# A change to a kernel

A Trainium2 kernel in Tile for eight cores. Each change is traced through the code before it is run; then its result is given, and at the end why.

## The inputs

From the reference program:

~~~python
kernel_name = 'mk_audio_tower_d1_tok_audfeat256_r4_3b5fea'
~~~

The reference program's inputs, by name, type and shape, before any split over the cores:

~~~text
x: bfloat16 [4, 750, 128]
L0_tok_kernel: bfloat16 [3, 128, 64]
L0_tok_bias: bfloat16 [64]
L0_tok_beta: bfloat16 [64]
L0_tok_moving_mean: bfloat16 [64]
L0_tok_moving_var: bfloat16 [64]
L0_attn_Wqkv: bfloat16 [64, 1536]
L0_attn_bqkv: bfloat16 [1536]
L0_attn_W0: bfloat16 [512, 64]
L0_attn_b0: bfloat16 [64]
L0_ffn_w1s: bfloat16 [255, 64]
L0_ffn_b1s: bfloat16 [255]
L0_ffn_w2s: bfloat16 [255, 64, 64]
L0_ffn_b2s: bfloat16 [255, 64]
~~~

## The kernel

This version passes the check below.

~~~python
import numpy as np
import ml_dtypes
import concourse.bass as bass
from concourse import mybir
F32 = mybir.dt.float32
BF16 = mybir.dt.bfloat16
F16 = mybir.dt.float16
ALU = mybir.AluOpType
ACTF = mybir.ActivationFunctionType
AX = mybir.AxisListType
HALF = 374
KT = 125
TT = 126
H = 8
D = 64
def input_shard_spec():
    return {}
def _consts():
    a = np.zeros((128, 256), np.float32)
    for col in range(256):
        j = col if col < 127 else col - 1
        if col == 127:
            a[127, col] = -1.0
            continue
        rights = 0
        while j > 0:
            parent = (j - 1) // 2
            right = j == 2 * parent + 2
            a[parent, col] = 1.0 if right else -1.0
            rights += int(right)
            j = parent
        a[127, col] = -float(rights)
    sel = np.zeros((128, 4, 8), np.float32)
    for two in range(2):
        for p in range(4):
            sel[64 * two:64 * two + 64, p, 2 * p + two] = 1.0
    return np.concatenate([np.eye(128, dtype=np.float32), a, sel.reshape(128, 32)], 1).astype(ml_dtypes.bfloat16)
def kernel(tc, ins, outs):
    nc = tc.nc
    V, S, G, T, SP = nc.vector, nc.scalar, nc.gpsimd, nc.tensor, nc.sync
    out = outs[0]
    const_d = nc.inline_tensor(_consts(), name="const_c")
    pid = nc.partition_id()
    c7 = pid // 7
    b = pid // 2
    def sv(v, lo, hi):
        return v.with_bounds(min_val=lo, max_val=hi)
    row_q = sv(b * 249 + (b // 3) * 3, 0, 750)
    row_k = sv((pid * HALF + 2992) // 3 + (pid // 4) * 2 + 2, 999, 1874)
    row_v = sv((pid * HALF + 5984) // 3 + ((pid + 6) // 8) * 2 + 4 - c7, 1998, 2872)
    row_o = sv(pid * HALF + b * 2, 0, 2624)
    q_off = sv(2 - b % 3, 0, 2)
    k_off = sv(2 - (pid * 2 + 1) % 3, 0, 2)
    v_off = sv(4 - (pid * 2 + 2) % 3 - c7 * 3, 0, 4)
    d_off = sv((pid % 2) * HALF + 2, 2, 376)
    x = ins["x"][:, :, :].rearrange("b n c -> (b n) c")
    def two_blocks(name, width):
        ap = ins[name][:]
        return bass.AP(ap.tensor, ap.offset, [[width, 128], [127 * width, 2], [1, width]])
    with (
        tc.sbuf_pool(name="w", bufs=1) as W,
        tc.sbuf_pool(name="work", bufs=2) as K,
        tc.psum_pool(name="big", bufs=3) as PB,
        tc.psum_pool(name="small", bufs=2) as PS,
    ):
        const = W.tile([128, 416], BF16, name="const")
        ident = const[:, 0:128]
        tree = const[:, 128:384]
        xq = W.tile([128, 2, 128], BF16, name="xq")
        xk = W.tile([128, 128], BF16, name="xk")
        xv = W.tile([128, 128], BF16, name="xv")
        xo = W.tile([128, 384], BF16, name="xo")
        kern = W.tile([128, 3, D], BF16, name="kern")
        wq = W.tile([65, 1536], BF16, name="wq")
        bn = W.tile([128, 4, D], BF16, name="bn")
        b0 = W.tile([128, D], BF16, name="b0")
        w0 = W.tile([128, 4, 2, D], BF16, name="w0")
        w1 = W.tile([128, 2, 65], BF16, name="w1")
        w2 = W.tile([128, 2, 4096], BF16, name="w2")
        b2 = W.tile([128, 2, D], BF16, name="b2")
        S.dma_start(out=const[:], in_=const_d[:, :])
        S.dma_start(out=kern[:], in_=ins["L0_tok_kernel"].rearrange("k c o -> c k o"))
        S.dma_start(out=bn[:, 0, :], in_=ins["L0_tok_moving_var"][None, :].to_broadcast([128, D]))
        SP.dma_start(out=xq[:126, :, :], in_=x[bass.ds(row_q, 252), :].rearrange("(g p) c -> p g c", p=126))
        SP.dma_start(out=xk[:, :], in_=x[bass.ds(row_k, 128), :])
        for i, n in ((1, "L0_tok_bias"), (2, "L0_tok_moving_mean"), (3, "L0_tok_beta")):
            S.dma_start(out=bn[:, i, :], in_=ins[n][None, :].to_broadcast([128, D]))
        G.dma_start(out=wq[:64, :], in_=ins["L0_attn_Wqkv"][:, :])
        G.dma_start(out=wq[64:65, :], in_=ins["L0_attn_bqkv"][None, :])
        SP.dma_start(out=xv[:, :], in_=x[bass.ds(row_v, 128), :])
        G.memset(xo[96:128, 128:384], 0.0)
        SP.dma_start(out=xo[0:125, :], in_=x[bass.ds(row_o, 375), :].rearrange("(p c) n -> p (c n)", c=3))
        SP.dma_start(out=xo[125:126, 0:128], in_=x[bass.ds(row_o + 375, 1), :])
        G.memset(w0[0:64, :, 1, :], 0.0)
        G.memset(w0[64:128, :, 0, :], 0.0)
        w0v = ins["L0_attn_W0"].rearrange("(d p two) o -> two d p o", p=4, two=2)
        for two in range(2):
            SP.dma_start(out=w0[64 * two:64 * two + 64, :, two, :], in_=w0v[two])
        SP.dma_start(out=b0[:], in_=ins["L0_attn_b0"][None, :].to_broadcast([128, D]))
        SP.dma_start(out=w1[:, :, 0:64], in_=two_blocks("L0_ffn_w1s", 64))
        SP.dma_start(out=w1[:, :, 64:65], in_=two_blocks("L0_ffn_b1s", 1))
        SP.dma_start(out=b2[:], in_=two_blocks("L0_ffn_b2s", 64))
        w2f = ins["L0_ffn_w2s"].rearrange("n d o -> n (d o)")
        for part in range(2):
            for blk in range(2):
                SP.dma_start(out=w2[:, blk, 2048 * part:2048 * part + 2048], in_=w2f[127 * blk:127 * blk + 128, 2048 * part:2048 * part + 2048])
        S.preload_act_table(ACTF.Sqrt)
        eps = W.tile([128, 2], F32, name="eps")
        G.memset(eps[:, 0:1], 1e-3)
        G.memset(eps[:, 1:2], 1e-5)
        mhalf = W.tile([128, 1], F32, name="mhalf")
        G.memset(mhalf[:], -0.5)
        lnT = W.tile([65, 4, 128], F16, name="lnT")
        G.memset(lnT[64:65, :, :], 1.0)
        z2T = [W.tile([65, n, KT], F16, name=f"z2T{n}") for n in (2, 1)]
        for t in z2T:
            G.memset(t[64:65, :, :], 1.0)
        qT = W.tile([128, 4, 768], F16, name="qT")
        G.memset(qT[:, :, 744:768], 0.0)
        kT = W.tile([128, 4, 384], F16, name="kT")
        vT = W.tile([128, 4, 384], F16, name="vT")
        G.memset(vT[:, :, 372:384], 0.0)
        xsO = W.tile([128, 3, TT], BF16, name="xsO")
        mine = W.tile([128, 3, D], BF16, name="mine")
        G.memset(mine[96:128, :, :], 0.0)
        ident16 = W.tile([128, 128], F16, name="ident16")
        G.tensor_copy(ident16[:], ident)
        sel = W.tile([128, 4, 8], F32, name="sel")
        G.tensor_copy(sel[:], const[:, 384:416].rearrange("q (p h) -> q p h", p=4))
        ident8 = W.tile([8, 8], F32, name="ident8")
        G.tensor_copy(ident8[:], const[0:8, 0:8])
        ks = W.tile([128, 3, D], BF16, name="ks")
        V.tensor_scalar(ks[:], kern[:], 0.0, 0.5, ALU.is_ge, ALU.subtract)
        inv4 = W.tile([128, D], F32, name="inv4")
        shift = W.tile([128, D], F32, name="shift")
        shift_b0 = W.tile([128, D], F32, name="shift_b0")
        std = W.tile([128, D], F32, name="std")
        S.activation(std[:], bn[:, 0, :], ACTF.Sqrt, bias=eps[:, 0:1])
        V.reciprocal(std[:], std[:])
        V.tensor_scalar(inv4[:], std[:], 4.0, None, ALU.mult)
        G.tensor_tensor(shift[:], bn[:, 1, :], bn[:, 2, :], ALU.subtract)
        G.tensor_tensor(shift[:], shift[:], std[:], ALU.mult)
        G.tensor_tensor(shift[:], shift[:], bn[:, 3, :], ALU.add)
        xsA = W.tile([128, 508], BF16, name="xsA")
        tp = PB.tile([128, 508], BF16, name="tp", tag="b")
        T.transpose(tp[:, 0:126], xq[:126, 0, :], ident[:126, :126])
        T.transpose(tp[:, 126:252], xq[:126, 1, :], ident[:126, :126])
        V.tensor_scalar(xsA[:, 0:252], tp[:, 0:252], 0.0, 0.5, ALU.is_ge, ALU.subtract)
        tp2 = PB.tile([128, 256], BF16, name="tp2", tag="b")
        T.transpose(tp2[:, 0:128], xk[:, :], ident)
        T.transpose(tp2[:, 128:256], xv[:, :], ident)
        V.tensor_scalar(xsA[:, 252:508], tp2[:], 0.0, 0.5, ALU.is_ge, ALU.subtract)
        starts = (0, 125, 252, 380)
        cv = PB.tile([128, 4, D], F32, name="cv", tag="b")
        for i in range(4):
            for k in range(3):
                T.matmul(cv[:TT, i, :], lhsT=xsA[:, starts[i] + k:starts[i] + k + TT], rhs=ks[:, k, :], start=k == 0, stop=k == 2)
        hA = W.tile([128, 4, D], F32, name="hA")
        ln = W.tile([128, 4, D], F16, name="ln")
        st = W.tile([128, 4, 6], F32, name="st")
        mv = W.tile([128, 4, 2], F32, name="mv")
        rs = W.tile([128, 4], F32, name="rs")
        nmr = W.tile([128, 4], F32, name="nmr")
        V.tensor_tensor(hA[:TT], cv[:TT], inv4[:TT, None, :].to_broadcast([TT, 4, D]), ALU.mult)
        V.tensor_tensor(hA[:TT], hA[:TT], shift[:TT, None, :].to_broadcast([TT, 4, D]), ALU.add)
        for i in range(4):
            V.bn_stats(st[:TT, i, :], hA[:TT, i, :])
        for i in range(4):
            V.bn_aggr(mv[:TT, i, :], st[:TT, i, :])
        S.activation(rs[:TT], mv[:TT, :, 1], ACTF.Sqrt, bias=eps[:TT, 1:2])
        V.reciprocal(rs[:TT], rs[:TT])
        S.preload_act_table(ACTF.Exp)
        V.scalar_tensor_tensor(nmr[:TT], mv[:TT, :, 0], -1.0, rs[:TT], ALU.mult, ALU.mult)
        for i in range(4):
            if i % 2 == 0:
                V.tensor_scalar(ln[:TT, i, :], hA[:TT, i, :], mv[:TT, i, 0:1], rs[:TT, i:i + 1], ALU.subtract, ALU.mult)
            else:
                S.activation(ln[:TT, i, :], hA[:TT, i, :], ACTF.Identity, bias=nmr[:TT, i:i + 1], scale=rs[:TT, i:i + 1])
        lp = PB.tile([64, 4, 128], F16, name="lp", tag="b")
        for i in (0, 1, 2, 3):
            T.transpose(lp[:, i, :TT], ln[:TT, i, :], ident16[:TT, :TT])
        V.tensor_copy(lnT[:64, :, :TT], lp[:, :, :TT])
        wr = W.tile([65, 3, 512], BF16, name="wr")
        for c in range(3):
            dst = wr[:, c, :].rearrange("j (h d) -> j d h", h=8)
            src = wq[:, c * 512:c * 512 + 512].rearrange("j (d h) -> j d h", h=8)
            if c == 0:
                G.tensor_copy(dst, src)
            else:
                S.copy(dst, src)
        def interleaved(t, p, off, n):
            return t[:, p, bass.ds(off, 3 * n)].rearrange("p (t c) -> p c t", c=3)
        def qk_proj(p):
            qp = PB.tile([128, 2, 512], F32, name="qp", tag="b")
            for c in range(3):
                T.matmul(qp[:, c // 2, (c % 2) * 250:(c % 2) * 250 + 250], lhsT=wr[:, c, 128 * p:128 * p + 128], rhs=lnT[:, 0:2, :125], start=True, stop=True)
            kp = PS.tile([128, 3, TT], F32, name="kp", tag="s")
            for c in range(3):
                T.matmul(kp[:, c, :], lhsT=wr[:, c, 128 * p:128 * p + 128], rhs=lnT[:, 2, :TT], start=True, stop=True)
            qdst = interleaved(qT, p, q_off, 250)
            V.tensor_scalar(qdst[:, 0:2, :], qp[:, 0, 0:500].rearrange("p (c t) -> p c t", c=2), 0.125, None, ALU.mult)
            S.mul(qdst[:, 2, :], qp[:, 1, 0:250], 0.125)
            S.copy(interleaved(kT, p, k_off, TT), kp[:])
        def v_proj(p):
            vp = PS.tile([128, 3, TT], F32, name="vp", tag="s")
            for c in range(3):
                T.matmul(vp[:, c, :], lhsT=wr[:, c, 128 * p:128 * p + 128], rhs=lnT[:, 3, :TT], start=True, stop=True)
            S.copy(interleaved(vT, p, v_off, TT), vp[:])
        hb = W.tile([128, 3, D], F32, name="hb")
        def own_tokens():
            G.tensor_tensor(shift_b0[:], shift[:], b0[:], ALU.add)
            op = PS.tile([128, 3, 128], BF16, name="op", tag="s")
            for c in range(3):
                T.transpose(op[:, c, :TT], xo[:TT, 128 * c:128 * c + 128], ident[:TT, :TT])
            V.tensor_scalar(xsO[:], op[:, :, :TT], 0.0, 0.5, ALU.is_ge, ALU.subtract)
            oc = PS.tile([128, 3, D], F32, name="oc", tag="s")
            for c in range(3):
                for k in range(3):
                    m, cc = (c + k) // 3, (c + k) % 3
                    T.matmul(oc[:KT, c, :], lhsT=xsO[:, cc, m:m + KT], rhs=ks[:, k, :], start=k == 0, stop=k == 2)
            V.tensor_tensor(hb[:KT], oc[:KT], inv4[:KT, None, :].to_broadcast([KT, 3, D]), ALU.mult)
            G.tensor_tensor(hb[:KT], hb[:KT], shift_b0[:KT, None, :].to_broadcast([KT, 3, D]), ALU.add)
        w1T = W.tile([65, 2, 128], BF16, name="w1T")
        def tree_weights():
            wp = PS.tile([65, 2, 128], BF16, name="wp", tag="s")
            for blk in range(2):
                T.transpose(wp[:, blk, :], w1[:, blk, :], ident)
            S.copy(w1T[:], wp[:])
            G.memset(w1T[:64, 0, 127:128], 0.0)
            G.memset(w1T[64:65, 0, 127:128], 1.0)
        Gt = [W.tile([128, H, D], F16, name=f"G{c}") for c in range(3)]
        nm = [W.tile([128, H], F32, name=f"nm{c}") for c in range(3)]
        sm = [W.tile([128, H], F32, name=f"sm{c}") for c in range(3)]
        dg = [W.tile([128, H], F32, name=f"dg{c}") for c in range(3)]
        def g_tile(c):
            gp = PS.tile([128, 512], F32, name="gp", tag="s")
            for p in range(4):
                T.matmul(gp[:KT, 128 * p:128 * p + 128], lhsT=vT[:, p, 4 + c:4 + c + 373:3], rhs=w0[:, p, :, :].rearrange("q t o -> q (t o)"), start=True, stop=True)
            S.copy(Gt[c][:KT].rearrange("p h o -> p (h o)"), gp[:KT, :])
        def attn_pair(c, p):
            sps = [PB.tile([128, 2, 512], F32, name="sp", tag="b") for _ in range(2)]
            for s in range(2):
                for two in range(2):
                    p0 = 64 * two
                    T.matmul(sps[two][:KT, s, :374], lhsT=kT[p0:p0 + 64, p, 2 + c:2 + c + 373:3], rhs=qT[p0:p0 + 64, p, 2 + 374 * s:376 + 374 * s], start=True, stop=True)
            for two in range(2):
                h = 2 * p + two
                V.tensor_reduce(nm[c][:KT, h:h + 1], sps[two][:KT, :, :374], axis=AX.XY, op=ALU.max, negate=True)
                junk = K.tile([128, 2, 374], BF16, name="junk")
                S.activation(junk[:KT], sps[two][:KT, :, :374], ACTF.Exp, bias=nm[c][:KT, h:h + 1], accum_out=sm[c][:KT, h:h + 1])
        def diag(c):
            prod = K.tile([128, 4, KT], F32, name="prod")
            qd = qT[:, :, bass.ds(d_off + c, 375)].rearrange("p h (t c) -> p h t c", c=3)[:, :, :, 0]
            G.tensor_tensor(prod[:], kT[:, :, 2 + c:2 + c + 373:3], qd, ALU.mult)
            dp = PS.tile([8, 128], F32, name="dp", tag="s")
            for p in range(4):
                T.matmul(dp[:, :KT], lhsT=sel[:, p, :], rhs=prod[:, p, :], start=p == 0, stop=p == 3)
            dT = K.tile([8, 128], F32, name="dT")
            S.copy(dT[:, :KT], dp[:, :KT])
            dq = PS.tile([128, H], F32, name="dq", tag="s")
            T.transpose(dq[:KT, :], dT[:, :KT], ident8[:])
            S.copy(dg[c][:KT], dq[:KT, :])
        aw = [W.tile([128, H], F32, name=f"aw{c}") for c in range(3)]
        h2 = [W.tile([128, D], F32, name=f"h2_{c}") for c in range(3)]
        z2 = [W.tile([128, D], F16, name=f"z2_{c}") for c in range(3)]
        def weigh(c, lo, hi):
            e = K.tile([128, H], F32, name="e")
            r = K.tile([128, H], F32, name="r")
            V.tensor_tensor(e[:KT, lo:hi], dg[c][:KT, lo:hi], nm[c][:KT, lo:hi], ALU.add)
            S.activation(e[:KT, lo:hi], e[:KT, lo:hi], ACTF.Exp)
            V.reciprocal(r[:KT, lo:hi], sm[c][:KT, lo:hi])
            V.tensor_tensor(aw[c][:KT, lo:hi], e[:KT, lo:hi], r[:KT, lo:hi], ALU.mult)
        def mix_pe(c):
            hp = PS.tile([128, D], F32, name="hp", tag="s")
            for h in range(H):
                dm = K.tile([128, KT], F16, name="dm")
                G.tensor_scalar(dm[:KT, :], ident16[:KT, :KT], aw[c][:KT, h:h + 1], None, ALU.mult)
                T.matmul(hp[:KT, :], lhsT=dm[:KT, :], rhs=Gt[c][:KT, h, :], start=h == 0, stop=h == H - 1)
            V.tensor_tensor(h2[c][:KT], hp[:KT, :], hb[:KT, c, :], ALU.add)
        def mix_dve(c, lo, hi):
            for h in range(lo, hi):
                V.scalar_tensor_tensor(h2[c][:KT], Gt[c][:KT, h, :], aw[c][:KT, h:h + 1], hb[:KT, c, :] if h == 0 else h2[c][:KT], ALU.mult, ALU.add)
        def norm2(c, zt):
            st2 = K.tile([128, 6], F32, name="st2")
            mv2 = K.tile([128, 2], F32, name="mv2")
            rs2 = K.tile([128, 1], F32, name="rs2")
            V.bn_stats(st2[:KT], h2[c][:KT])
            V.bn_aggr(mv2[:KT], st2[:KT])
            V.tensor_scalar(rs2[:KT], mv2[:KT, 1:2], 1e-5, None, ALU.add)
            G.tensor_tensor(rs2[:KT], rs2[:KT], mhalf[:KT], ALU.pow)
            V.tensor_scalar(z2[c][:KT], h2[c][:KT], mv2[:KT, 0:1], rs2[:KT], ALU.subtract, ALU.mult)
            zp = PS.tile([64, 128], F16, name="zp", tag="s")
            T.transpose(zp[:, :KT], z2[c][:KT, :], ident16[:KT, :KT])
            V.tensor_copy(zt, zp[:, :KT])
        def paths(n, zt):
            lg = PS.tile([128, 2, n], F32, name="lg", tag="s")
            for blk in range(2):
                T.matmul(lg[:, blk, :], lhsT=w1T[:, blk, :], rhs=zt, start=True, stop=True)
            g = K.tile([128, n], BF16, name=f"g{n}")
            V.tensor_scalar(g[:], lg[:, 0, :], 0.0, None, ALU.is_gt)
            al = K.tile([128, 2, n], F32, name=f"al{n}")
            S.activation(al[:], lg[:], ACTF.Abs)
            S.activation(al[:], al[:], ACTF.Gelu)
            cp = PS.tile([128, 2, n], F32, name="cp", tag="s")
            for blk in range(2):
                T.matmul(cp[:, blk, :], lhsT=tree[:, 128 * blk:128 * blk + 128], rhs=g[:], start=True, stop=True)
            pw = W.tile([128, 2, n], BF16, name=f"pw{n}")
            V.scalar_tensor_tensor(pw[:], cp[:], -0.5, al[:], ALU.is_ge, ALU.mult)
            return pw
        def leaf(c, pw, col, by_act):
            acc = PS.tile([128, D], F32, name="acc", tag="s")
            for blk in range(2):
                T.matmul(acc[:KT, :], lhsT=pw[:, blk, col:col + KT], rhs=b2[:, blk, :], start=blk == 0, stop=False)
            for q in range(4):
                we = PB.tile([128, 2, 512], F32, name="we", tag="b")
                for s in range(2):
                    for blk in range(2):
                        T.matmul(we[:KT, s, :], lhsT=pw[:, blk, col:col + KT], rhs=w2[:, blk, 1024 * q + 512 * s:1024 * q + 512 * s + 512], start=blk == 0, stop=blk == 1)
                for s in range(2):
                    zz = K.tile([128, 8, D], BF16, name="zz", bufs=4)
                    src = we[:KT, s, :].rearrange("p (d o) -> p d o", d=8)
                    d0 = 16 * q + 8 * s
                    xb = z2[c][:KT, d0:d0 + 8, None].to_broadcast([KT, 8, D])
                    if 2 * q + s in by_act:
                        ev = K.tile([128, 8, D], BF16, name="ev", bufs=3)
                        S.copy(ev[:KT], src)
                        G.tensor_tensor(zz[:KT], ev[:KT], xb, ALU.mult)
                    else:
                        V.tensor_tensor(zz[:KT], src, xb, ALU.mult)
                    for dd in range(8):
                        T.matmul(acc[:KT, :], lhsT=ident[:KT, :KT], rhs=zz[:KT, dd, :], start=False, stop=q == 3 and s == 1 and dd == 7)
            V.tensor_tensor(mine[:KT, c, :], acc[:KT, :], h2[c][:KT], ALU.add)
        of = out[:, :, :].rearrange("b n o -> (b n) o")
        every = W.tile([128, 8, 3 * D], BF16, name="every")
        grp = [list(range(8))]
        for p in range(4):
            qk_proj(p)
            attn_pair(0, p)
            if p == 1:
                own_tokens()
            if p == 2:
                tree_weights()
        for p in range(4):
            v_proj(p)
        diag(0)
        g_tile(0)
        for p in range(4):
            attn_pair(1, p)
            if p == 0:
                weigh(0, 0, 8)
                mix_pe(0)
                norm2(0, z2T[0][:64, 0, :])
        diag(1)
        g_tile(1)
        diag(2)
        g_tile(2)
        for p in range(4):
            attn_pair(2, p)
            if p == 0:
                weigh(1, 0, 8)
                mix_pe(1)
                norm2(1, z2T[0][:64, 1, :])
            if p == 2:
                weigh(2, 0, 4)
                mix_dve(2, 0, 4)
        weigh(2, 4, 8)
        mix_dve(2, 4, 8)
        norm2(2, z2T[1][:64, 0, :])
        pwa = paths(2 * KT, z2T[0][:, :, :].rearrange("p a b -> p (a b)"))
        pwb = paths(KT, z2T[1][:, 0, :])
        leaf(0, pwa, 0, (1, 4, 7))
        leaf(1, pwa, KT, (1, 4, 7))
        leaf(2, pwb, 0, (1, 4))
        with tc.collective(replica_groups=grp, shared_outs=[every[:]], sems=1) as cc:
            (recv,) = cc.sems
            cc.remote_dma_broadcast_einops(every[:], mine[:].rearrange("p c o -> p (c o)"), remote_sem=recv, repeat="R p f -> S p R f")
            cc.wait_inc(recv, 16, acquire=[every[:]])
        main = of.rearrange("(r n) o -> r n o", r=8)
        SP.dma_start(out=main[:, 0:372, :].rearrange("r (p c) o -> p r (c o)", c=3), in_=every[0:124, :, :])
        S.dma_start(out=main[:, 372:374, :].rearrange("r (p c) o -> p r (c o)", c=2), in_=every[124:125, :, 0:128])
~~~

## The check

Each version is built for the chip and then run in the instruction-level simulator with its race detector on. The run must end, and the outputs must be finite and agree with the reference within bounds. A version can fail by a data race, a semaphore race, a deadlock, NaN or inf, wrong values, a read of memory that it has not written, or a refusal by the build. The simulator fills memory that was never written with NaN and refuses most reads of bytes that still belong to an earlier tile. Tile gives a tile its slot at its first write; tiles of one tag take their slots in the order in which the code first writes them, while other ready work may be reordered; a deadlock over slots is found when the kernel is built.

## Change 1, to the kernel above

~~~diff
--- before.py
+++ after.py
@@ -40,19 +40,6 @@
     V, S, G, T, SP = nc.vector, nc.scalar, nc.gpsimd, nc.tensor, nc.sync
     out = outs[0]
     const_d = nc.inline_tensor(_consts(), name="const_c")
-    pid = nc.partition_id()
-    c7 = pid // 7
-    b = pid // 2
-    def sv(v, lo, hi):
-        return v.with_bounds(min_val=lo, max_val=hi)
-    row_q = sv(b * 249 + (b // 3) * 3, 0, 750)
-    row_k = sv((pid * HALF + 2992) // 3 + (pid // 4) * 2 + 2, 999, 1874)
-    row_v = sv((pid * HALF + 5984) // 3 + ((pid + 6) // 8) * 2 + 4 - c7, 1998, 2872)
-    row_o = sv(pid * HALF + b * 2, 0, 2624)
-    q_off = sv(2 - b % 3, 0, 2)
-    k_off = sv(2 - (pid * 2 + 1) % 3, 0, 2)
-    v_off = sv(4 - (pid * 2 + 2) % 3 - c7 * 3, 0, 4)
-    d_off = sv((pid % 2) * HALF + 2, 2, 376)
     x = ins["x"][:, :, :].rearrange("b n c -> (b n) c")
     def two_blocks(name, width):
         ap = ins[name][:]
@@ -78,21 +65,36 @@
         w1 = W.tile([128, 2, 65], BF16, name="w1")
         w2 = W.tile([128, 2, 4096], BF16, name="w2")
         b2 = W.tile([128, 2, D], BF16, name="b2")
-        S.dma_start(out=const[:], in_=const_d[:, :])
-        S.dma_start(out=kern[:], in_=ins["L0_tok_kernel"].rearrange("k c o -> c k o"))
-        S.dma_start(out=bn[:, 0, :], in_=ins["L0_tok_moving_var"][None, :].to_broadcast([128, D]))
+        S.preload_act_table_set("natural_log_exp_and_others")
+        SP.dma_start(out=bn[:, 0, :], in_=ins["L0_tok_moving_var"][None, :].to_broadcast([128, D]))
+        SP.dma_start(out=wq[:64, :], in_=ins["L0_attn_Wqkv"][:, :])
+        SP.dma_start(out=kern[:], in_=ins["L0_tok_kernel"].rearrange("k c o -> c k o"))
+        G.dma_start(out=const[:], in_=const_d[:, :])
+        eps = W.tile([128, 3], F32, name="eps")
+        V.memset(eps[:, 0:1], 1e-3)
+        V.memset(eps[:, 1:2], 1e-5)
+        V.memset(eps[:, 2:3], float(np.log(4.0)))
+        for i, n in ((1, "L0_tok_bias"), (2, "L0_tok_moving_mean"), (3, "L0_tok_beta")):
+            G.dma_start(out=bn[:, i, :], in_=ins[n][None, :].to_broadcast([128, D]))
+        G.dma_start(out=wq[64:65, :], in_=ins["L0_attn_bqkv"][None, :])
+        pid = nc.partition_id()
+        c7 = pid // 7
+        b = pid // 2
+        def sv(v, lo, hi):
+            return v.with_bounds(min_val=lo, max_val=hi)
+        row_q = sv(b * 249 + (b // 3) * 3, 0, 750)
+        row_k = sv((pid * HALF + 2992) // 3 + (pid // 4) * 2 + 2, 999, 1874)
+        row_v = sv((pid * HALF + 5984) // 3 + ((pid + 6) // 8) * 2 + 4 - c7, 1998, 2872)
+        row_o = sv(pid * HALF + b * 2, 0, 2624)
+        q_off = sv(2 - b % 3, 0, 2)
+        k_off = sv(2 - (pid * 2 + 1) % 3, 0, 2)
+        v_off = sv(4 - (pid * 2 + 2) % 3 - c7 * 3, 0, 4)
+        d_off = sv((pid % 2) * HALF + 2, 2, 376)
         SP.dma_start(out=xq[:126, :, :], in_=x[bass.ds(row_q, 252), :].rearrange("(g p) c -> p g c", p=126))
         SP.dma_start(out=xk[:, :], in_=x[bass.ds(row_k, 128), :])
-        for i, n in ((1, "L0_tok_bias"), (2, "L0_tok_moving_mean"), (3, "L0_tok_beta")):
-            S.dma_start(out=bn[:, i, :], in_=ins[n][None, :].to_broadcast([128, D]))
-        G.dma_start(out=wq[:64, :], in_=ins["L0_attn_Wqkv"][:, :])
-        G.dma_start(out=wq[64:65, :], in_=ins["L0_attn_bqkv"][None, :])
         SP.dma_start(out=xv[:, :], in_=x[bass.ds(row_v, 128), :])
-        G.memset(xo[96:128, 128:384], 0.0)
         SP.dma_start(out=xo[0:125, :], in_=x[bass.ds(row_o, 375), :].rearrange("(p c) n -> p (c n)", c=3))
         SP.dma_start(out=xo[125:126, 0:128], in_=x[bass.ds(row_o + 375, 1), :])
-        G.memset(w0[0:64, :, 1, :], 0.0)
-        G.memset(w0[64:128, :, 0, :], 0.0)
         w0v = ins["L0_attn_W0"].rearrange("(d p two) o -> two d p o", p=4, two=2)
         for two in range(2):
             SP.dma_start(out=w0[64 * two:64 * two + 64, :, two, :], in_=w0v[two])
@@ -104,90 +106,93 @@
         for part in range(2):
             for blk in range(2):
                 SP.dma_start(out=w2[:, blk, 2048 * part:2048 * part + 2048], in_=w2f[127 * blk:127 * blk + 128, 2048 * part:2048 * part + 2048])
-        S.preload_act_table(ACTF.Sqrt)
-        eps = W.tile([128, 2], F32, name="eps")
-        G.memset(eps[:, 0:1], 1e-3)
-        G.memset(eps[:, 1:2], 1e-5)
-        mhalf = W.tile([128, 1], F32, name="mhalf")
-        G.memset(mhalf[:], -0.5)
-        lnT = W.tile([65, 4, 128], F16, name="lnT")
-        G.memset(lnT[64:65, :, :], 1.0)
-        z2T = [W.tile([65, n, KT], F16, name=f"z2T{n}") for n in (2, 1)]
-        for t in z2T:
-            G.memset(t[64:65, :, :], 1.0)
-        qT = W.tile([128, 4, 768], F16, name="qT")
-        G.memset(qT[:, :, 744:768], 0.0)
-        kT = W.tile([128, 4, 384], F16, name="kT")
-        vT = W.tile([128, 4, 384], F16, name="vT")
-        G.memset(vT[:, :, 372:384], 0.0)
-        xsO = W.tile([128, 3, TT], BF16, name="xsO")
-        mine = W.tile([128, 3, D], BF16, name="mine")
-        G.memset(mine[96:128, :, :], 0.0)
-        ident16 = W.tile([128, 128], F16, name="ident16")
-        G.tensor_copy(ident16[:], ident)
-        sel = W.tile([128, 4, 8], F32, name="sel")
-        G.tensor_copy(sel[:], const[:, 384:416].rearrange("q (p h) -> q p h", p=4))
-        ident8 = W.tile([8, 8], F32, name="ident8")
-        G.tensor_copy(ident8[:], const[0:8, 0:8])
-        ks = W.tile([128, 3, D], BF16, name="ks")
-        V.tensor_scalar(ks[:], kern[:], 0.0, 0.5, ALU.is_ge, ALU.subtract)
         inv4 = W.tile([128, D], F32, name="inv4")
         shift = W.tile([128, D], F32, name="shift")
-        shift_b0 = W.tile([128, D], F32, name="shift_b0")
-        std = W.tile([128, D], F32, name="std")
-        S.activation(std[:], bn[:, 0, :], ACTF.Sqrt, bias=eps[:, 0:1])
-        V.reciprocal(std[:], std[:])
-        V.tensor_scalar(inv4[:], std[:], 4.0, None, ALU.mult)
+        S.activation(inv4[:], bn[:, 0, :], ACTF.Ln, bias=eps[:, 0:1])
+        S.activation(inv4[:], inv4[:], ACTF.Exp, bias=eps[:, 2:3], scale=-0.5)
+        ks = W.tile([128, 3, D], BF16, name="ks")
+        ksi = W.tile([128, 3, D], F16, name="ksi")
+        V.tensor_scalar(ks[:], kern[:], 0.0, 0.5, ALU.is_ge, ALU.subtract)
+        V.tensor_tensor(ksi[:], ks[:], inv4[:, None, :].to_broadcast([128, 3, D]), ALU.mult)
         G.tensor_tensor(shift[:], bn[:, 1, :], bn[:, 2, :], ALU.subtract)
-        G.tensor_tensor(shift[:], shift[:], std[:], ALU.mult)
+        G.tensor_tensor(shift[:], shift[:], inv4[:], ALU.mult)
+        G.tensor_scalar(shift[:], shift[:], 0.25, None, ALU.mult)
         G.tensor_tensor(shift[:], shift[:], bn[:, 3, :], ALU.add)
+        lnT = W.tile([65, 4, 128], F16, name="lnT")
+        ones = W.tile([1, 128], F32, name="ones")
+        V.memset(ones[:], 1.0)
+        V.memset(lnT[64:65, :, :], 1.0)
+        ident16 = W.tile([128, 128], F16, name="ident16")
+        V.tensor_copy(ident16[:], ident)
+        wr = W.tile([65, 3, 512], BF16, name="wr")
+        for c in range(3):
+            dst = wr[:, c, :].rearrange("j (h d) -> j d h", h=8)
+            src = wq[:, c * 512:c * 512 + 512].rearrange("j (d h) -> j d h", h=8)
+            if c == 0:
+                V.tensor_copy(dst, src)
+            else:
+                S.copy(dst, src)
         xsA = W.tile([128, 508], BF16, name="xsA")
-        tp = PB.tile([128, 508], BF16, name="tp", tag="b")
-        T.transpose(tp[:, 0:126], xq[:126, 0, :], ident[:126, :126])
-        T.transpose(tp[:, 126:252], xq[:126, 1, :], ident[:126, :126])
-        V.tensor_scalar(xsA[:, 0:252], tp[:, 0:252], 0.0, 0.5, ALU.is_ge, ALU.subtract)
-        tp2 = PB.tile([128, 256], BF16, name="tp2", tag="b")
-        T.transpose(tp2[:, 0:128], xk[:, :], ident)
-        T.transpose(tp2[:, 128:256], xv[:, :], ident)
-        V.tensor_scalar(xsA[:, 252:508], tp2[:], 0.0, 0.5, ALU.is_ge, ALU.subtract)
-        starts = (0, 125, 252, 380)
-        cv = PB.tile([128, 4, D], F32, name="cv", tag="b")
-        for i in range(4):
-            for k in range(3):
-                T.matmul(cv[:TT, i, :], lhsT=xsA[:, starts[i] + k:starts[i] + k + TT], rhs=ks[:, k, :], start=k == 0, stop=k == 2)
-        hA = W.tile([128, 4, D], F32, name="hA")
         ln = W.tile([128, 4, D], F16, name="ln")
         st = W.tile([128, 4, 6], F32, name="st")
         mv = W.tile([128, 4, 2], F32, name="mv")
         rs = W.tile([128, 4], F32, name="rs")
         nmr = W.tile([128, 4], F32, name="nmr")
-        V.tensor_tensor(hA[:TT], cv[:TT], inv4[:TT, None, :].to_broadcast([TT, 4, D]), ALU.mult)
-        V.tensor_tensor(hA[:TT], hA[:TT], shift[:TT, None, :].to_broadcast([TT, 4, D]), ALU.add)
-        for i in range(4):
-            V.bn_stats(st[:TT, i, :], hA[:TT, i, :])
-        for i in range(4):
-            V.bn_aggr(mv[:TT, i, :], st[:TT, i, :])
-        S.activation(rs[:TT], mv[:TT, :, 1], ACTF.Sqrt, bias=eps[:TT, 1:2])
-        V.reciprocal(rs[:TT], rs[:TT])
-        S.preload_act_table(ACTF.Exp)
-        V.scalar_tensor_tensor(nmr[:TT], mv[:TT, :, 0], -1.0, rs[:TT], ALU.mult, ALU.mult)
-        for i in range(4):
-            if i % 2 == 0:
-                V.tensor_scalar(ln[:TT, i, :], hA[:TT, i, :], mv[:TT, i, 0:1], rs[:TT, i:i + 1], ALU.subtract, ALU.mult)
-            else:
-                S.activation(ln[:TT, i, :], hA[:TT, i, :], ACTF.Identity, bias=nmr[:TT, i:i + 1], scale=rs[:TT, i:i + 1])
-        lp = PB.tile([64, 4, 128], F16, name="lp", tag="b")
-        for i in (0, 1, 2, 3):
-            T.transpose(lp[:, i, :TT], ln[:TT, i, :], ident16[:TT, :TT])
-        V.tensor_copy(lnT[:64, :, :TT], lp[:, :, :TT])
-        wr = W.tile([65, 3, 512], BF16, name="wr")
-        for c in range(3):
-            dst = wr[:, c, :].rearrange("j (h d) -> j d h", h=8)
-            src = wq[:, c * 512:c * 512 + 512].rearrange("j (d h) -> j d h", h=8)
-            if c == 0:
-                G.tensor_copy(dst, src)
-            else:
-                S.copy(dst, src)
+        def tokens(srcs, col, groups, cvs, pool, tag):
+            tp = pool.tile([128, 256], BF16, name="tp", tag=tag)
+            at = 0
+            for s in srcs:
+                n = s.shape[0]
+                T.transpose(tp[:, at:at + n], s, ident[:n, :n])
+                at += n
+            V.tensor_scalar(xsA[:, col:col + at], tp[:, 0:at], 0.0, 0.5, ALU.is_ge, ALU.subtract)
+            for i, first in groups:
+                for k in range(3):
+                    T.matmul(cvs[:TT, i, :], lhsT=xsA[:, first + k:first + k + TT], rhs=ksi[:, k, :], start=k == 0, stop=False)
+                T.matmul(cvs[:TT, i, :], lhsT=ones[:, :TT], rhs=shift[0:1, :], start=False, stop=True)
+        def normalize(lo, hi, cvs):
+            for i in range(lo, hi):
+                V.bn_stats(st[:TT, i, :], cvs[:TT, i, :])
+            for i in range(lo, hi):
+                V.bn_aggr(mv[:TT, i, :], st[:TT, i, :])
+            S.activation(rs[:TT, lo:hi], mv[:TT, lo:hi, 1], ACTF.Ln, bias=eps[:TT, 1:2])
+            S.activation(rs[:TT, lo:hi], rs[:TT, lo:hi], ACTF.Exp, scale=-0.5)
+            V.scalar_tensor_tensor(nmr[:TT, lo:hi], mv[:TT, lo:hi, 0], -1.0, rs[:TT, lo:hi], ALU.mult, ALU.mult)
+            for i in range(lo, hi):
+                if i % 2 == 0:
+                    V.tensor_scalar(ln[:TT, i, :], cvs[:TT, i, :], mv[:TT, i, 0:1], rs[:TT, i:i + 1], ALU.subtract, ALU.mult)
+                else:
+                    S.activation(ln[:TT, i, :], cvs[:TT, i, :], ACTF.Identity, bias=nmr[:TT, i:i + 1], scale=rs[:TT, i:i + 1])
+            lp = PS.tile([64, 4, 128], F16, name="lp", tag="s")
+            for i in range(lo, hi):
+                T.transpose(lp[:, i, :TT], ln[:TT, i, :], ident16[:TT, :TT])
+            V.tensor_copy(lnT[:64, lo:hi, :TT], lp[:, lo:hi, :TT])
+        cv = PB.tile([128, 4, D], F32, name="cv", tag="b")
+        tokens([xq[:126, 0, :], xq[:126, 1, :]], 0, ((0, 0), (1, 125)), cv, PS, "s")
+        tokens([xk[:, :]], 252, ((2, 252),), cv, PS, "s")
+        normalize(0, 3, cv)
+        tokens([xv[:, :]], 380, ((3, 380),), cv, PS, "s")
+        normalize(3, 4, cv)
+        z2T = [W.tile([65, n, KT], F16, name=f"z2T{n}") for n in (2, 1)]
+        for t in z2T:
+            G.memset(t[64:65, :, :], 1.0)
+        qT = W.tile([128, 4, 768], F16, name="qT")
+        kT = W.tile([128, 4, 384], F16, name="kT")
+        vT = W.tile([128, 4, 384], F16, name="vT")
+        G.memset(qT[:, :, 744:768], 0.0)
+        G.memset(vT[:, :, 372:384], 0.0)
+        G.memset(xo[96:128, 128:384], 0.0)
+        G.memset(w0[0:64, :, 1, :], 0.0)
+        G.memset(w0[64:128, :, 0, :], 0.0)
+        mhalf = W.tile([128, 1], F32, name="mhalf")
+        G.memset(mhalf[:], -0.5)
+        sel = W.tile([128, 4, 8], F32, name="sel")
+        G.tensor_copy(sel[:], const[:, 384:416].rearrange("q (p h) -> q p h", p=4))
+        shift_b0 = W.tile([128, D], F32, name="shift_b0")
+        G.tensor_tensor(shift_b0[:], shift[:], b0[:], ALU.add)
+        xsO = W.tile([128, 3, TT], BF16, name="xsO")
+        mine = W.tile([128, 3, D], BF16, name="mine")
+        G.memset(mine[96:128, :, :], 0.0)
         def interleaved(t, p, off, n):
             return t[:, p, bass.ds(off, 3 * n)].rearrange("p (t c) -> p c t", c=3)
         def qk_proj(p):
@@ -199,16 +204,18 @@
                 T.matmul(kp[:, c, :], lhsT=wr[:, c, 128 * p:128 * p + 128], rhs=lnT[:, 2, :TT], start=True, stop=True)
             qdst = interleaved(qT, p, q_off, 250)
             V.tensor_scalar(qdst[:, 0:2, :], qp[:, 0, 0:500].rearrange("p (c t) -> p c t", c=2), 0.125, None, ALU.mult)
+            S.copy(interleaved(kT, p, k_off, TT), kp[:])
             S.mul(qdst[:, 2, :], qp[:, 1, 0:250], 0.125)
-            S.copy(interleaved(kT, p, k_off, TT), kp[:])
         def v_proj(p):
             vp = PS.tile([128, 3, TT], F32, name="vp", tag="s")
             for c in range(3):
                 T.matmul(vp[:, c, :], lhsT=wr[:, c, 128 * p:128 * p + 128], rhs=lnT[:, 3, :TT], start=True, stop=True)
-            S.copy(interleaved(vT, p, v_off, TT), vp[:])
+            if p % 2 == 0:
+                V.tensor_copy(interleaved(vT, p, v_off, TT), vp[:])
+            else:
+                S.copy(interleaved(vT, p, v_off, TT), vp[:])
         hb = W.tile([128, 3, D], F32, name="hb")
         def own_tokens():
-            G.tensor_tensor(shift_b0[:], shift[:], b0[:], ALU.add)
             op = PS.tile([128, 3, 128], BF16, name="op", tag="s")
             for c in range(3):
                 T.transpose(op[:, c, :TT], xo[:TT, 128 * c:128 * c + 128], ident[:TT, :TT])
@@ -225,69 +232,69 @@
             wp = PS.tile([65, 2, 128], BF16, name="wp", tag="s")
             for blk in range(2):
                 T.transpose(wp[:, blk, :], w1[:, blk, :], ident)
-            S.copy(w1T[:], wp[:])
+            V.tensor_copy(w1T[:], wp[:])
             G.memset(w1T[:64, 0, 127:128], 0.0)
             G.memset(w1T[64:65, 0, 127:128], 1.0)
         Gt = [W.tile([128, H, D], F16, name=f"G{c}") for c in range(3)]
         nm = [W.tile([128, H], F32, name=f"nm{c}") for c in range(3)]
         sm = [W.tile([128, H], F32, name=f"sm{c}") for c in range(3)]
-        dg = [W.tile([128, H], F32, name=f"dg{c}") for c in range(3)]
+        dg = W.tile([128, 3, H], F32, name="dg")
         def g_tile(c):
             gp = PS.tile([128, 512], F32, name="gp", tag="s")
             for p in range(4):
                 T.matmul(gp[:KT, 128 * p:128 * p + 128], lhsT=vT[:, p, 4 + c:4 + c + 373:3], rhs=w0[:, p, :, :].rearrange("q t o -> q (t o)"), start=True, stop=True)
-            S.copy(Gt[c][:KT].rearrange("p h o -> p (h o)"), gp[:KT, :])
-        def attn_pair(c, p):
-            sps = [PB.tile([128, 2, 512], F32, name="sp", tag="b") for _ in range(2)]
+            if c == 0:
+                S.copy(Gt[c][:KT].rearrange("p h o -> p (h o)"), gp[:KT, :])
+            else:
+                V.tensor_copy(Gt[c][:KT].rearrange("p h o -> p (h o)"), gp[:KT, :])
+        def attn(c, h):
+            p, p0 = h // 2, 64 * (h % 2)
+            sp = PB.tile([128, 2, 512], F32, name="sp", tag="b")
             for s in range(2):
-                for two in range(2):
-                    p0 = 64 * two
-                    T.matmul(sps[two][:KT, s, :374], lhsT=kT[p0:p0 + 64, p, 2 + c:2 + c + 373:3], rhs=qT[p0:p0 + 64, p, 2 + 374 * s:376 + 374 * s], start=True, stop=True)
-            for two in range(2):
-                h = 2 * p + two
-                V.tensor_reduce(nm[c][:KT, h:h + 1], sps[two][:KT, :, :374], axis=AX.XY, op=ALU.max, negate=True)
-                junk = K.tile([128, 2, 374], BF16, name="junk")
-                S.activation(junk[:KT], sps[two][:KT, :, :374], ACTF.Exp, bias=nm[c][:KT, h:h + 1], accum_out=sm[c][:KT, h:h + 1])
-        def diag(c):
-            prod = K.tile([128, 4, KT], F32, name="prod")
-            qd = qT[:, :, bass.ds(d_off + c, 375)].rearrange("p h (t c) -> p h t c", c=3)[:, :, :, 0]
-            G.tensor_tensor(prod[:], kT[:, :, 2 + c:2 + c + 373:3], qd, ALU.mult)
-            dp = PS.tile([8, 128], F32, name="dp", tag="s")
-            for p in range(4):
-                T.matmul(dp[:, :KT], lhsT=sel[:, p, :], rhs=prod[:, p, :], start=p == 0, stop=p == 3)
-            dT = K.tile([8, 128], F32, name="dT")
-            S.copy(dT[:, :KT], dp[:, :KT])
-            dq = PS.tile([128, H], F32, name="dq", tag="s")
-            T.transpose(dq[:KT, :], dT[:, :KT], ident8[:])
-            S.copy(dg[c][:KT], dq[:KT, :])
+                T.matmul(sp[:KT, s, :374], lhsT=kT[p0:p0 + 64, p, 2 + c:2 + c + 373:3], rhs=qT[p0:p0 + 64, p, 2 + 374 * s:376 + 374 * s], start=True, stop=True)
+            V.tensor_reduce(nm[c][:KT, h:h + 1], sp[:KT, :, :374], axis=AX.XY, op=ALU.max, negate=True)
+            junk = K.tile([128, 2, 374], BF16, name="junk")
+            S.activation(junk[:KT], sp[:KT, :, :374], ACTF.Exp, bias=nm[c][:KT, h:h + 1], accum_out=sm[c][:KT, h:h + 1])
+        def diag():
+            dq = PS.tile([128, 3, H], F32, name="dq", tag="s")
+            for c in range(3):
+                prod = K.tile([128, 4, KT], F32, name="prod", bufs=3)
+                qd = qT[:, :, bass.ds(d_off + c, 375)].rearrange("p h (t c) -> p h t c", c=3)[:, :, :, 0]
+                G.tensor_tensor(prod[:], kT[:, :, 2 + c:2 + c + 373:3], qd, ALU.mult)
+                for p in range(4):
+                    T.matmul(dq[:KT, c, :], lhsT=prod[:, p, :], rhs=sel[:, p, :], start=p == 0, stop=p == 3)
+            V.tensor_copy(dg[:KT], dq[:KT])
         aw = [W.tile([128, H], F32, name=f"aw{c}") for c in range(3)]
         h2 = [W.tile([128, D], F32, name=f"h2_{c}") for c in range(3)]
         z2 = [W.tile([128, D], F16, name=f"z2_{c}") for c in range(3)]
         def weigh(c, lo, hi):
             e = K.tile([128, H], F32, name="e")
             r = K.tile([128, H], F32, name="r")
-            V.tensor_tensor(e[:KT, lo:hi], dg[c][:KT, lo:hi], nm[c][:KT, lo:hi], ALU.add)
+            V.tensor_tensor(e[:KT, lo:hi], dg[:KT, c, lo:hi], nm[c][:KT, lo:hi], ALU.add)
             S.activation(e[:KT, lo:hi], e[:KT, lo:hi], ACTF.Exp)
             V.reciprocal(r[:KT, lo:hi], sm[c][:KT, lo:hi])
             V.tensor_tensor(aw[c][:KT, lo:hi], e[:KT, lo:hi], r[:KT, lo:hi], ALU.mult)
-        def mix_pe(c):
+        def mix(c, parts):
             hp = PS.tile([128, D], F32, name="hp", tag="s")
-            for h in range(H):
-                dm = K.tile([128, KT], F16, name="dm")
-                G.tensor_scalar(dm[:KT, :], ident16[:KT, :KT], aw[c][:KT, h:h + 1], None, ALU.mult)
-                T.matmul(hp[:KT, :], lhsT=dm[:KT, :], rhs=Gt[c][:KT, h, :], start=h == 0, stop=h == H - 1)
+            for eng, lo, hi in parts:
+                weigh(c, lo, hi)
+                gm = K.tile([128, H, D], F16, name="gm")
+                eng.tensor_tensor(gm[:KT, lo:hi, :], Gt[c][:KT, lo:hi, :], aw[c][:KT, lo:hi, None].to_broadcast([KT, hi - lo, D]), ALU.mult)
+                for h in range(lo, hi):
+                    T.matmul(hp[:KT, :], lhsT=ident16[:KT, :KT], rhs=gm[:KT, h, :], start=h == 0, stop=h == H - 1)
             V.tensor_tensor(h2[c][:KT], hp[:KT, :], hb[:KT, c, :], ALU.add)
-        def mix_dve(c, lo, hi):
-            for h in range(lo, hi):
-                V.scalar_tensor_tensor(h2[c][:KT], Gt[c][:KT, h, :], aw[c][:KT, h:h + 1], hb[:KT, c, :] if h == 0 else h2[c][:KT], ALU.mult, ALU.add)
-        def norm2(c, zt):
+        def norm2(c, zt, on_act):
             st2 = K.tile([128, 6], F32, name="st2")
             mv2 = K.tile([128, 2], F32, name="mv2")
             rs2 = K.tile([128, 1], F32, name="rs2")
             V.bn_stats(st2[:KT], h2[c][:KT])
             V.bn_aggr(mv2[:KT], st2[:KT])
-            V.tensor_scalar(rs2[:KT], mv2[:KT, 1:2], 1e-5, None, ALU.add)
-            G.tensor_tensor(rs2[:KT], rs2[:KT], mhalf[:KT], ALU.pow)
+            if on_act:
+                S.activation(rs2[:KT], mv2[:KT, 1:2], ACTF.Ln, bias=eps[:KT, 1:2])
+                S.activation(rs2[:KT], rs2[:KT], ACTF.Exp, scale=-0.5)
+            else:
+                G.tensor_scalar(rs2[:KT], mv2[:KT, 1:2], 1e-5, None, ALU.add)
+                G.tensor_tensor(rs2[:KT], rs2[:KT], mhalf[:KT], ALU.pow)
             V.tensor_scalar(z2[c][:KT], h2[c][:KT], mv2[:KT, 0:1], rs2[:KT], ALU.subtract, ALU.mult)
             zp = PS.tile([64, 128], F16, name="zp", tag="s")
             T.transpose(zp[:, :KT], z2[c][:KT, :], ident16[:KT, :KT])
@@ -307,70 +314,81 @@
             pw = W.tile([128, 2, n], BF16, name=f"pw{n}")
             V.scalar_tensor_tensor(pw[:], cp[:], -0.5, al[:], ALU.is_ge, ALU.mult)
             return pw
-        def leaf(c, pw, col, by_act):
-            acc = PS.tile([128, D], F32, name="acc", tag="s")
-            for blk in range(2):
-                T.matmul(acc[:KT, :], lhsT=pw[:, blk, col:col + KT], rhs=b2[:, blk, :], start=blk == 0, stop=False)
-            for q in range(4):
-                we = PB.tile([128, 2, 512], F32, name="we", tag="b")
-                for s in range(2):
-                    for blk in range(2):
-                        T.matmul(we[:KT, s, :], lhsT=pw[:, blk, col:col + KT], rhs=w2[:, blk, 1024 * q + 512 * s:1024 * q + 512 * s + 512], start=blk == 0, stop=blk == 1)
-                for s in range(2):
-                    zz = K.tile([128, 8, D], BF16, name="zz", bufs=4)
-                    src = we[:KT, s, :].rearrange("p (d o) -> p d o", d=8)
-                    d0 = 16 * q + 8 * s
-                    xb = z2[c][:KT, d0:d0 + 8, None].to_broadcast([KT, 8, D])
-                    if 2 * q + s in by_act:
-                        ev = K.tile([128, 8, D], BF16, name="ev", bufs=3)
-                        S.copy(ev[:KT], src)
-                        G.tensor_tensor(zz[:KT], ev[:KT], xb, ALU.mult)
-                    else:
-                        V.tensor_tensor(zz[:KT], src, xb, ALU.mult)
-                    for dd in range(8):
-                        T.matmul(acc[:KT, :], lhsT=ident[:KT, :KT], rhs=zz[:KT, dd, :], start=False, stop=q == 3 and s == 1 and dd == 7)
-            V.tensor_tensor(mine[:KT, c, :], acc[:KT, :], h2[c][:KT], ALU.add)
+        pws, accs, wes, zzs = {}, {}, {}, {}
+        def leaf_weights(c, q):
+            pw, col = pws[c]
+            we = wes[c, q] = PB.tile([128, 2, 512], F32, name="we", tag="b")
+            for s in range(2):
+                for blk in range(2):
+                    T.matmul(we[:KT, s, :], lhsT=pw[:, blk, col:col + KT], rhs=w2[:, blk, 1024 * q + 512 * s:1024 * q + 512 * s + 512], start=blk == 0, stop=blk == 1)
+        def leaf_scale(c, q):
+            we = wes.pop((c, q))
+            zzs[c, q] = []
+            for s in (1, 0):
+                zz = K.tile([128, 8, D], BF16, name="zz", bufs=6)
+                src = we[:KT, s, :].rearrange("p (d o) -> p d o", d=8)
+                d0 = 16 * q + 8 * s
+                xb = z2[c][:KT, d0:d0 + 8, None].to_broadcast([KT, 8, D])
+                if s == 1:
+                    ev = K.tile([128, 8, D], BF16, name="ev", bufs=3)
+                    S.copy(ev[:KT], src)
+                    G.tensor_tensor(zz[:KT], ev[:KT], xb, ALU.mult)
+                else:
+                    V.tensor_tensor(zz[:KT], src, xb, ALU.mult)
+                zzs[c, q].insert(0, zz)
+        def leaf_sum(c, q):
+            if q == 0:
+                pw, col = pws[c]
+                accs[c] = PS.tile([128, D], F32, name="acc", tag="s")
+                for blk in range(2):
+                    T.matmul(accs[c][:KT, :], lhsT=pw[:, blk, col:col + KT], rhs=b2[:, blk, :], start=blk == 0, stop=False)
+            for s, zz in enumerate(zzs.pop((c, q))):
+                for dd in range(8):
+                    T.matmul(accs[c][:KT, :], lhsT=ident[:KT, :KT], rhs=zz[:KT, dd, :], start=False, stop=q == 3 and s == 1 and dd == 7)
+            if q == 3:
+                V.tensor_tensor(mine[:KT, c, :], accs[c][:KT, :], h2[c][:KT], ALU.add)
         of = out[:, :, :].rearrange("b n o -> (b n) o")
         every = W.tile([128, 8, 3 * D], BF16, name="every")
         grp = [list(range(8))]
-        for p in range(4):
-            qk_proj(p)
-            attn_pair(0, p)
-            if p == 1:
-                own_tokens()
-            if p == 2:
-                tree_weights()
+        qk_proj(0)
+        for h in range(H):
+            if h % 2 == 0 and h < 6:
+                qk_proj(h // 2 + 1)
+            attn(0, h)
         for p in range(4):
             v_proj(p)
-        diag(0)
+        diag()
+        own_tokens()
         g_tile(0)
-        for p in range(4):
-            attn_pair(1, p)
-            if p == 0:
-                weigh(0, 0, 8)
-                mix_pe(0)
-                norm2(0, z2T[0][:64, 0, :])
-        diag(1)
-        g_tile(1)
-        diag(2)
-        g_tile(2)
-        for p in range(4):
-            attn_pair(2, p)
-            if p == 0:
-                weigh(1, 0, 8)
-                mix_pe(1)
-                norm2(1, z2T[0][:64, 1, :])
-            if p == 2:
-                weigh(2, 0, 4)
-                mix_dve(2, 0, 4)
-        weigh(2, 4, 8)
-        mix_dve(2, 4, 8)
-        norm2(2, z2T[1][:64, 0, :])
+        for h in range(H):
+            attn(1, h)
+            if h == 1:
+                mix(0, [(G, 0, 8)])
+                norm2(0, z2T[0][:64, 0, :], False)
+            if h == 3:
+                g_tile(1)
+            if h == 5:
+                g_tile(2)
+                tree_weights()
+        for h in range(H):
+            attn(2, h)
+            if h == 1:
+                mix(1, [(G, 0, 8)])
+                norm2(1, z2T[0][:64, 1, :], False)
+        mix(2, [(G, 0, 5), (V, 5, 8)])
+        norm2(2, z2T[1][:64, 0, :], True)
         pwa = paths(2 * KT, z2T[0][:, :, :].rearrange("p a b -> p (a b)"))
-        pwb = paths(KT, z2T[1][:, 0, :])
-        leaf(0, pwa, 0, (1, 4, 7))
-        leaf(1, pwa, KT, (1, 4, 7))
-        leaf(2, pwb, 0, (1, 4))
+        pws[0], pws[1] = (pwa, 0), (pwa, KT)
+        units = [(c, q) for c in range(3) for q in range(4)]
+        for u in units[:3]:
+            leaf_weights(*u)
+        for n, u in enumerate(units):
+            if n == 1:
+                pws[2] = (paths(KT, z2T[1][:, 0, :]), 0)
+            leaf_scale(*u)
+            if n + 3 < len(units):
+                leaf_weights(*units[n + 3])
+            leaf_sum(*u)
         with tc.collective(replica_groups=grp, shared_outs=[every[:]], sems=1) as cc:
             (recv,) = cc.sems
             cc.remote_dma_broadcast_einops(every[:], mine[:].rearrange("p c o -> p (c o)"), remote_sem=recv, repeat="R p f -> S p R f")
~~~

### Trace

1. Hunks in order.
- Hunk 1: the `pid` and offset expressions leave the top of the kernel.
- Hunk 2: a table-set preload is added. The `bn`, `wq[:64]`, `kern` and `const` loads change queue. `eps` grows to three columns. `pid` reappears before the `xq` load. The memsets of `xo` and `w0` leave their places before the loads.
- Hunk 3: `inv4` comes from Ln and Exp. `ksi` (F16) and `ones` (F32) are new. `tokens` and `normalize` replace the straight code, with `tp` and `lp` now in the "s" tag. The memsets of `qT`, `vT`, `xo` and `w0` reappear after them.
- Hunk 4: copies swap engines, and the `shift_b0` add moves earlier.
- Hunk 5: `attn` works per head, `diag` fills one `dg` tile, `mix` uses `gm`, and `norm2` gets an Ln/Exp form.
- Hunk 6: the leaf becomes a three-stage pipeline, and the main loops are reordered.

2. Moved offsets. `row_q` is first read at the `xq` load, right after its definition. `q_off`, `k_off`, `v_off` and `d_off` are read in later functions. Nothing reads a name too early.

3. Scale arithmetic. `inv4 = exp(-0.5*ln(var+1e-3) + ln 4)`, which is 4/std as before. `shift` is `(bias-mean)*inv4*0.25 + beta`, also the old value. `eps[:, 2:3]` is written by `V.memset` before the Exp that reads it. The set name is the one the Trainium skill lists as holding both exp and ln. The implementation of `preload_act_table_set` is not printed.

4. Conv groups. For i=0, three matmuls run with `lhsT=xsA[:, 0+k:126+k]` and `rhs=ksi[:, k, :]`. Then `ones[:, :TT]` (1x126, F32) times `shift[0:1, :]` (1x64, F32) closes the group. Do the mixed types matter? BF16 with F16 already occurs in `wr` x `lnT`, and the last pair is F32 on both sides. All products add in fp32 PSUM. Only k=0 has `start`, so each group clears the bits once and the next group opens after the last has closed. Earlier columns keep their data, since the clear touches bits and not data.

5. `xsA` coverage. The first call writes 0:252 and reads up to 125+2+126=253 exclusive; column 252 needs checking. The slice for k=2 is 127:253, and its last column is 252, which is written by the second call.

6. That needs a closer count: `first + k : first + k + TT` with first=125, k=2, TT=126 gives 127:253, whose end is exclusive, so columns 127 to 252 are read. Column 252 belongs to the `xk` part, which `tokens([xk...], 252, ...)` writes only later. The old code had the same slices but wrote both halves of `xsA` before any conv matmul. So does the first call read an unwritten column? Yes: `xsA[:, 252]` has no writer in program order before `T.matmul(cvs[:TT, 1, :], lhsT=xsA[:, 127:253], ...)`. `xsA` is a new tile whose only earlier writer is `V.tensor_scalar(xsA[:, 0:252], ...)`, because `at` is 126+126=252. The later write of 252:380 is even a write-after-read against this matmul, so it is ordered behind it. The read meets bytes never written, on every schedule.

7. Effect of that column. It is lhsT column 125, so it lands in row 125 of `cv[:, 1, :]`. `normalize` takes `cvs[:TT]` rows 0 to 125, so `bn_stats` and `ln[:TT, 1, :]` carry row 125, and the transpose `lp[:, 1, :TT]` reads it. An unwritten NaN there would meet every output column of that transpose if it is computed as a matmul. `qk_proj` reads `lnT[:, 0:2, :125]`, which leaves token column 125 out. The first event is still the read of unwritten SBUF.

8. The other calls. Group 2 reads 252+2+126=380 exclusive, all written by the second call. Group 3 reads up to 380+2+126=508, written by the third call. Group 0 ends at 128. Only group 1 runs over.

9. `xo`. `SP.dma_start(out=xo[0:125, :], ...)` now precedes `G.memset(xo[96:128, 128:384], 0.0)`. The two overlap on partitions 96 to 124, columns 128 to 383. Tile keeps the later write after the earlier one, so the memset wipes two of every three tokens in those partitions. `own_tokens` then transposes zeros, and `is_ge` 0 turns them into +0.5. `hb`, `h2` and the output are finite but wrong for c=0 to 2 around those rows. No later line rewrites `xo`.

10. `w0`. The memset of `[0:64, :, 1, :]` and the load of `[0:64, :, 0, :]` are disjoint, and so are the upper halves. The move is harmless. `qT` 744:768 and `vT` 372:384 are still cleared before `qk_proj` and `v_proj` write.

11. PSUM slots. Tag "b" has 3 slots of 4 KiB (6 banks) and tag "s" has 2 slots of one bank, 8 in all. In the leaf, units 0 to 2 fill "b"; `leaf_scale(0)` drains one before `leaf_weights` of unit 3. `acc` of c=0 holds one "s" slot from n=0 to n=3. At n=1 `lg` takes the other, and `cp` follows once `g` and the Abs have read `lg`. `acc` of c=1 comes at n=4, after the first is read. `pws[2]` is set at n=1 and needed at n=5 for unit 8. No cycle forms.

12. `mix` and `diag`. `gm` has two slots, and the two parts in `mix(2, ...)` use one each, writing 0:5 and 5:8 and reading only those ranges. `dq` columns c are separate closed groups. GpSimd operands in `mix` and `norm2` are all SBUF.

13. Weighing. Two faults are certain. The conv of group 1 reads `xsA` column 252 before anything writes it, very early and on every schedule. The wiped `xo` rows would give wrong values, seen only when the outputs are compared. The unwritten read comes first and would be reported at that matmul, as an uninitialized read or as the NaN it carries. The forecast is a failure by a read of memory never written.

Verdict before the run: it reads memory that it has not written, or goes out of bounds (chance of passing: 2 in 100).

### Result

The version read memory that it had not written, or went out of bounds.

~~~text
concourse.bass_interp.WorkerFailure: Worker process crashed during simulation: 1 (exit code 1), 2 (exit code 1), 3 (exit code 1), 5 (exit code 1), 6 (exit code 1), 7 (exit code 1), 8 (exit code 1)
Worker 1 raised RuntimeError: Attempt to read data for sbuf tensor xsA_176 (id: 28) accessed memory that's partially uninitialized
(The other workers' errors are in this exception's `raised`, and on stderr.)
~~~

## Trying a fix

Step 6 found it: `xsA_176` (id: 28) is "partially uninitialized" at column 252, read by group 1 through slice 127:253. A repair can fill that column first; its row 125 is never used. Step 9's `xo` memset must also return ahead of the loads.

~~~diff
--- before.py
+++ after.py
@@ -94,4 +94,5 @@
         SP.dma_start(out=xk[:, :], in_=x[bass.ds(row_k, 128), :])
         SP.dma_start(out=xv[:, :], in_=x[bass.ds(row_v, 128), :])
+        G.memset(xo[96:128, 128:384], 0.0)
         SP.dma_start(out=xo[0:125, :], in_=x[bass.ds(row_o, 375), :].rearrange("(p c) n -> p (c n)", c=3))
         SP.dma_start(out=xo[125:126, 0:128], in_=x[bass.ds(row_o + 375, 1), :])
@@ -134,4 +135,5 @@
                 S.copy(dst, src)
         xsA = W.tile([128, 508], BF16, name="xsA")
+        V.memset(xsA[:, 252:253], 0.0)
         ln = W.tile([128, 4, D], F16, name="ln")
         st = W.tile([128, 4, 6], F32, name="st")
@@ -182,5 +184,4 @@
         G.memset(qT[:, :, 744:768], 0.0)
         G.memset(vT[:, :, 372:384], 0.0)
-        G.memset(xo[96:128, 128:384], 0.0)
         G.memset(w0[0:64, :, 1, :], 0.0)
         G.memset(w0[64:128, :, 0, :], 0.0)
~~~

Column 252 holds zero when group 1 reads it, and the `xk` write replaces it after that read. Token 125 of group 1 stays finite and is left out by `:125`. The `xo` loads again land over the zeros. No tile or slot is added. What remains is risk hidden behind the early stop: the F16 rounding of `ksi`, the Ln/Exp forms, and the reordered leaf pipeline. Chance of passing: 85 in 100.

The patched version passed the check.

The run confirms that the two repairs together pass (the new `xsA` memset, and the `xo` memset moved back by the other two hunks); neither was tested alone, and the patched version was not run on a chip. The patch cures both faults and keeps the staging. The text before the patch says "its row 125 is never used": in fact `normalize` and its transpose read that row, and only `lnT[:, 0:2, :125]` drops it. Filling the `xk` columns before group 1 would also mend `xsA`, but gives up part of the staging.

## Why change 1 failed

The deciding rule is that a read by `T.matmul` must meet written bytes, whether or not its result is kept. Before the change both halves of `xsA` were filled ahead of every conv matmul. For `xo`, overlapping writes keep program order, so the zeros stood safely ahead of the loads. On a chip finite leftovers in the column would be dropped; whether a leftover NaN stays in its column through the transpose was not run.

The trace in hindsight. The forecast was right. Step 6 decided it, correcting step 5, which had left the column to the second call.

The first result settles the unwritten read. It does not test step 9, since that run ended at `xsA`. By the code step 9 holds, and the patched version, with the `xo` memset back ahead of the loads, passed. No run had the late memset alone, so the wrong values it would give were never seen. Step 7's NaN spread through the transpose was conditional and stays open.

To carry over. When a bulk fill of a buffer is split into stages with consumers between them, compute the last column that each consumer's window reads and compare it with what has been written by then, even where the resulting row is thrown away. When a memset moves, check that no load which it overlaps now stands before it.
